# Moving the output-projection product and its PSUM copy to a common slot in the TensorE and ScalarE software pipelines of the linear-attention and batch-norm kernel

A Trainium2 kernel in raw Bass, reviewed for correctness before it was run.

## The reference

~~~python
import numpy as np
import jax
import jax.numpy as jnp
def _softmax(x, axis=-1):
    return jax.nn.softmax(x, axis=axis)
def _gelu(x):
    return jax.nn.gelu(x, approximate=True)
def _silu(x):
    return jax.nn.silu(x)
def _sigmoid(x):
    return jax.nn.sigmoid(x)
def _layernorm(x, axis=-1, eps=1e-05):
    m = jnp.mean(x, axis=axis, keepdims=True)
    v = jnp.var(x, axis=axis, keepdims=True)
    return (x - m) / jnp.sqrt(v + eps)
def _scatter_add(tgt, idx, src, axis=0):
    return tgt.at[idx].add(src)
def _segment_sum(src, seg, n):
    return jax.ops.segment_sum(src, seg, n)
kernel_name = 'mk_conv_seq_d1_conv_nchw512_r4_563306'
def setup_inputs(seed: int=0):
    np.random.seed(seed)
    _w = jnp.asarray
    def _rec_inputs():
        import jax
        import jax.numpy as jnp
        _gk = jax.random.key(seed)
        x = -0.000125 + 0.9999 * jax.random.normal(jax.random.fold_in(_gk, 1), (16, 128, 16, 16), jnp.float32)
        return x
    x = _rec_inputs()
    def _L0_conv_setup():
        import jax, jax.numpy as jnp
        import numpy as np
        B, C, H, W, HEADS = (16, 128, 16, 16, 8)
        EPS = 1e-05
        key = jax.random.key(seed)
        ks = jax.random.split(key, 5)
        s = C ** (-0.5)
        return {'x': jax.random.normal(ks[0], (B, C, H, W), dtype=jnp.float32), 'Wq': jax.random.normal(ks[1], (C, C), dtype=jnp.float32) * s, 'Wk': jax.random.normal(ks[2], (C, C), dtype=jnp.float32) * s, 'Wv': jax.random.normal(ks[3], (C, C), dtype=jnp.float32) * s, 'Wo': jax.random.normal(ks[4], (C, C), dtype=jnp.float32) * s, 'gamma': jnp.ones((C,), dtype=jnp.float32), 'beta': jnp.zeros((C,), dtype=jnp.float32)}
    _L0_conv_all = _L0_conv_setup()
    _L0_conv_in = {k: v for k, v in _L0_conv_all.items() if k in ('Wq', 'Wk', 'Wv', 'Wo', 'gamma', 'beta')}
    del _L0_conv_all
    return {'x': x, 'L0_conv_Wq': _L0_conv_in['Wq'], 'L0_conv_Wk': _L0_conv_in['Wk'], 'L0_conv_Wv': _L0_conv_in['Wv'], 'L0_conv_Wo': _L0_conv_in['Wo'], 'L0_conv_gamma': _L0_conv_in['gamma'], 'L0_conv_beta': _L0_conv_in['beta']}
def reference(x, L0_conv_Wq, L0_conv_Wk, L0_conv_Wv, L0_conv_Wo, L0_conv_gamma, L0_conv_beta):
    import jax
    import jax.numpy as jnp
    def _L0_conv_ref(x, Wq, Wk, Wv, Wo, gamma, beta):
        import jax, jax.numpy as jnp
        import numpy as np
        B, C, H, W, HEADS = (16, 128, 16, 16, 8)
        EPS = 1e-05
        Bb, Cc, Hh, Ww = x.shape
        d = Cc // HEADS
        n = Hh * Ww
        def proj(Wt):
            return jnp.einsum('oc,bchw->bohw', Wt, x).reshape(Bb, HEADS, d, n)
        q = proj(Wq)
        k = proj(Wk)
        v = proj(Wv)
        k = jax.nn.softmax(k, axis=-2)
        context = jnp.einsum('bhdn,bhen->bhde', k, v)
        out = jnp.einsum('bhdn,bhde->bhen', q, context)
        out = out.reshape(Bb, Cc, Hh, Ww)
        out = jnp.einsum('oc,bchw->bohw', Wo, out)
        y = out + x
        mean = jnp.mean(y, axis=(0, 2, 3), keepdims=True)
        var = jnp.var(y, axis=(0, 2, 3), keepdims=True)
        yn = (y - mean) * jax.lax.rsqrt(var + EPS)
        return yn * gamma[None, :, None, None] + beta[None, :, None, None]
    def _gn(v, G=32, eps=1e-05):
        B_, C_, H_, W_ = v.shape
        g = v.reshape(B_, G, C_ // G, H_, W_)
        m = jnp.mean(g, axis=(2, 3, 4), keepdims=True)
        s = jnp.var(g, axis=(2, 3, 4), keepdims=True)
        return ((g - m) / jnp.sqrt(s + eps)).reshape(v.shape)
    def _ln_c(v, eps=1e-06):
        m = jnp.mean(v, axis=1, keepdims=True)
        s = jnp.var(v, axis=1, keepdims=True)
        return (v - m) / jnp.sqrt(s + eps)
    def _ln_t(v, eps=1e-05):
        m = jnp.mean(v, axis=-1, keepdims=True)
        s = jnp.var(v, axis=-1, keepdims=True)
        return (v - m) / jnp.sqrt(s + eps)
    def _to_tokens(v):
        B_, C_, H_, W_ = v.shape
        return v.reshape(B_, C_, H_ * W_).transpose(0, 2, 1)
    def _from_tokens(t, like):
        B_, C_, H_, W_ = like.shape
        return t.transpose(0, 2, 1).reshape(B_, C_, H_, W_)
    x = _L0_conv_ref(x, L0_conv_Wq, L0_conv_Wk, L0_conv_Wv, L0_conv_Wo, L0_conv_gamma, L0_conv_beta)
    return x
_drawn_inputs = setup_inputs
def setup_inputs(seed=0):
    import zlib
    import numpy as np
    out = dict(_drawn_inputs(seed))
    spreads = {'L0_conv_gamma': (1.0, 0.2), 'L0_conv_beta': (0.0, 0.1)}
    factors = {}
    for name, (base, spread) in spreads.items():
        noise = np.random.default_rng([zlib.crc32(name.encode()), seed]).standard_normal(out[name].shape)
        drawn = base * np.exp(spread * noise) if base else spread * noise
        out[name] = jnp.asarray(drawn.astype(out[name].dtype))
    for name, factor in factors.items():
        out[name] = (out[name] * factor).astype(out[name].dtype)
    return out
~~~

## The kernel before

This version passed the check below.

~~~python
from contextlib import ExitStack
import concourse.bass as bass
from concourse import mybir
ALU = mybir.AluOpType
ACT = mybir.ActivationFunctionType
AX = mybir.AxisListType
F32 = mybir.dt.float32
F32R = mybir.dt.float32r
BF16 = mybir.dt.bfloat16
B = 16
C = 128
N = 256
HEADS = 8
D = C // HEADS
CH = N // 128
T = 64
PAIRS = B // 2
PN = 2 * N
EPS = 1e-5
EXTRA = 2
LAST = PAIRS - 1
IN_PSUM = PAIRS - 3
LO_BY_VECTOR = 2
WARM_UP = 7
STORES = [
    (0, 1, [("vector", 0, 1)]),
    (4, 6, [("vector", 4, 6)]),
    (1, 2, [("vector", 1, 2)]),
    (8, 12, [("vector", 8, 10), ("scalar", 10, 12)]),
    (2, 4, [("vector", 2, 4)]),
    (12, 16, [("vector", 12, 14), ("vector", 14, 16)]),
    (6, 8, [("scalar", 6, 8)]),
]
def attention_batchnorm(nc: bass.Bass, x, w, affine, out):
    with ExitStack() as ctx:
        def sb(name, shape, dt=F32):
            return ctx.enter_context(nc.sbuf_tensor(name, shape, dt))
        def ps(name, shape, dt=F32):
            return ctx.enter_context(nc.psum_tensor(name, shape, dt))
        def sem(name):
            return ctx.enter_context(nc.semaphore(name))
        w_sb = sb("w_sb", [C, 4 * C])
        wkv = w_sb[:, 0:2 * C]
        wq = w_sb[:, 2 * C:3 * C]
        woT = w_sb[:, 3 * C:4 * C]
        wkv_hi = sb("wkv_hi", [C, 2 * C], F32R)
        wkv_lo = sb("wkv_lo", [C, 2 * C], F32R)
        same_head = sb("same_head", [C, C])
        head_mask = sb("head_mask", [C, T])
        identity = sb("identity", [C, 2, C], BF16)
        gamma_beta = sb("gamma_beta", [C, 2])
        x_sb = sb("x_sb", [C, PAIRS, PN])
        y_sb = sb("y_sb", [C, PAIRS, PN])
        x_hi = sb("x_hi", [C, PAIRS, PN], F32R)
        x_lo = sb("x_lo", [C, PAIRS, PN], F32R)
        k_max = sb("k_max", [128, PAIRS, 2, CH * HEADS])
        probs = sb("probs", [128, PAIRS, 2 * CH, C])
        k_sum = sb("k_sum", [128, PAIRS, 2, CH * HEADS])
        k_inv = sb("k_inv", [128, PAIRS, 2, CH * HEADS])
        v_sb = sb("v_sb", [128, PAIRS, 2 * CH, C])
        ct_sb = sb("ct_sb", [C, PAIRS, 2, T])
        u_sb = sb("u_sb", [C, PAIRS, 2 * C])
        a_hi = sb("a_hi", [C, PAIRS, 2 * C], F32R)
        a_lo = sb("a_lo", [C, PAIRS, 2 * C], F32R)
        stats = sb("stats", [C, (PAIRS + 1) * 6])
        mean_var = sb("mean_var", [C, 2])
        eps = sb("eps", [C, 1])
        std = sb("std", [C, 1])
        rstd = sb("rstd", [C, 1])
        mean_gamma = sb("mean_gamma", [C, 1])
        scale = sb("scale", [C, 1])
        shift = sb("shift", [C, 1])
        banks = ps("banks", [128, 8, 512])
        def kv_bank(p):
            return 6 if p == EXTRA else 2 * ((p - (p > EXTRA)) % 2)
        def kv_before(p):
            return max((q for q in range(p) if kv_bank(q) == kv_bank(p)), default=None)
        def kv_ps(p):
            return banks[:, kv_bank(p):kv_bank(p) + 2, :].rearrange("n i (g c) -> n (i g) c", g=CH)
        wkv_landed = sem("wkv_landed")
        wqo_landed = sem("wqo_landed")
        affine_landed = sem("affine_landed")
        x_landed = [sem(f"x_landed{i}") for i in range(8)]
        mask_step = sem("mask_step")
        consts_ready = sem("consts_ready")
        w_hi_ready = sem("w_hi_ready")
        w_lo_ready = sem("w_lo_ready")
        x_hi_ready = sem("x_hi_ready")
        x_lo_ready = sem("x_lo_ready")
        first_lo_ready = sem("first_lo_ready")
        kv_ready = sem("kv_ready")
        max_ready = sem("max_ready")
        shift_ready = sem("shift_ready")
        exp_ready = sem("exp_ready")
        sum_ready = sem("sum_ready")
        inv_ready = sem("inv_ready")
        probs_ready = sem("probs_ready")
        v_ready = sem("v_ready")
        ct_ready = sem("ct_ready")
        ct_masked = sem("ct_masked")
        u_ready = sem("u_ready")
        u_copied = sem("u_copied")
        a_ready = sem("a_ready")
        a_hi_ready = sem("a_hi_ready")
        a_lo_ready = sem("a_lo_ready")
        y_ready = sem("y_ready")
        y_copied = sem("y_copied")
        y_counted = sem("y_counted")
        aggregated = sem("aggregated")
        rstd_ready = sem("rstd_ready")
        mean_gamma_ready = sem("mean_gamma_ready")
        affine_ready = sem("affine_ready")
        std_ready = sem("std_ready")
        out_by_vector = sem("out_by_vector")
        out_by_scalar = sem("out_by_scalar")
        stored = sem("stored")
        PIECES = [(0, 1), (1, 2), (2, 4), (4, 6), (6, 8), (8, 10), (10, 12), (12, 16)]
        x_view = x_sb[:, :, :].rearrange("c p (b n) -> c (p b) n", n=N)
        y_view = y_sb[:, :, :].rearrange("c p (b n) -> c (p b) n", n=N)
        def parts(p, alone):
            return [(0, 1), (1, 2)] if p in alone else [(0, 2)]
        def run_slots(*stages):
            for t in range(-8, PAIRS + 8):
                for stage, back, alone, *some in stages:
                    first, end = some or (0, PAIRS)
                    if first <= t - back < end:
                        for lo, hi in parts(t - back, alone):
                            stage(t - back, lo, hi)
        SOFTMAX = (0, 1, LAST)
        CONTEXT = (LAST,)
        def ct_ps(p, lo, hi):
            return banks[:, 3 if (p, lo) == (LAST, 1) else 4, lo * T:hi * T]
        def u_ps(p, lo, hi):
            return banks[:, 1 if (p, lo) == (LAST, 1) else 5, lo * C:hi * C]
        def a_ps(p, lo, hi):
            return banks[:, 4 if (p, lo) == (LAST, 1) else 6, lo * C:hi * C]
        def y_ps(p, lo, hi):
            if p == LAST:
                return banks[:, lo, 0:N]
            return banks[:, 2 if p == IN_PSUM else 7, lo * N:hi * N]
        def y_source(lo, hi):
            if hi <= 2 * IN_PSUM:
                return y_view[:, lo:hi, :]
            if lo == 2 * LAST:
                return banks[:, 0:2, 0:N]
            return y_ps(lo // 2, 0, 2).rearrange("c (b n) -> c b n", n=N)
        block = ctx.enter_context(nc.Block())
        @block.sync
        def _(sp):
            for i, (lo, hi) in enumerate(PIECES):
                sp.dma_start(x_view[:, lo:hi, :], x[:, lo:hi, :]).then_inc(x_landed[i], 16)
                if i == 4:
                    sp.dma_start(w_sb[:, 2 * C:4 * C], w[:, 2 * C:4 * C]).then_inc(wqo_landed, 16)
            sp.dma_start(gamma_beta[:, :], affine).then_inc(affine_landed, 16)
            vector_steps = scalar_steps = 0
            for lo, hi, made_by in STORES:
                for engine, _, _ in made_by:
                    if engine == "vector":
                        vector_steps += 1
                        sp.wait_ge(out_by_vector, vector_steps)
                    else:
                        scalar_steps += 1
                        sp.wait_ge(out_by_scalar, scalar_steps)
                sp.dma_start(out[:, lo:hi, :], y_view[:, lo:hi, :]).then_inc(stored, 16)
            sp.wait_ge(stored, 16 * len(STORES))
        @block.gpsimd
        def _(pool):
            nc.gpsimd.memset(same_head[:, :], 1.0).then_inc(mask_step, 1)
            nc.gpsimd.memset(identity[:, :, :], 0.0).then_inc(mask_step, 1)
            pool.wait_ge(mask_step, 2)
            blocks = same_head[:, :].rearrange("p (h d) -> p h d", d=D)
            nc.gpsimd.affine_select(out=blocks, in_=blocks, compare_op=ALU.is_ge, fill=0.0, base=0,
                                    pattern=[[-D, HEADS], [0, D]], channel_multiplier=1).then_inc(mask_step, 1)
            pool.wait_ge(mask_step, 3)
            nc.gpsimd.affine_select(out=blocks, in_=blocks, compare_op=ALU.is_ge, fill=0.0, base=D - 1,
                                    pattern=[[D, HEADS], [0, D]], channel_multiplier=-1).then_inc(mask_step, 1)
            pool.wait_ge(mask_step, 4)
            nc.gpsimd.tensor_tensor(head_mask[:, :], same_head[:, 0:T], same_head[:, T:2 * T],
                                    ALU.add).then_inc(consts_ready, 1)
            nc.gpsimd.affine_select(out=identity[:, :, :], in_=identity[:, :, :], compare_op=ALU.not_equal,
                                    fill=1.0, base=0, pattern=[[0, 2], [-1, C]],
                                    channel_multiplier=1).then_inc(consts_ready, 1)
            def split_lo(p, lo, hi):
                px = slice(lo * N, hi * N)
                pool.wait_ge(x_hi_ready, 2 * p + hi)
                nc.gpsimd.tensor_tensor(x_lo[:, p, px], x_sb[:, p, px], x_hi[:, p, px].bitcast(F32),
                                        ALU.subtract).then_inc(x_lo_ready, hi - lo)
            def normalise(p, lo, hi):
                pool.wait_ge(inv_ready, 2 * p + hi)
                inv = k_inv[:, p, lo:hi, :].rearrange("n i (g o) -> n (i g) o", o=1)
                heads = probs[:, p, CH * lo:CH * hi].rearrange("n g (h d) -> n (g h) d", d=D)
                nc.gpsimd.tensor_tensor(heads, heads, inv.to_broadcast([128, (hi - lo) * CH * HEADS, D]),
                                        ALU.mult).then_inc(probs_ready, hi - lo)
            run_slots((normalise, -2, SOFTMAX), (split_lo, -6, SOFTMAX, LO_BY_VECTOR, PAIRS))
        @block.scalar
        def _(act):
            act.dma_start(w_sb[:, 0:2 * C], w[:, 0:2 * C]).then_inc(wkv_landed, 16)
            def split_hi(p, lo, hi):
                for i, (first, end) in enumerate(PIECES):
                    if 2 * p + lo <= first < 2 * p + hi:
                        act.wait_ge(x_landed[i], 16)
                px = slice(lo * N, hi * N)
                nc.scalar.activation(x_hi[:, p, px], x_sb[:, p, px], ACT.Copy).then_inc(x_hi_ready, hi - lo)
            def exponentials(p, lo, hi):
                act.wait_ge(shift_ready, 2 * p + hi)
                chunks = probs[:, p, CH * lo:CH * hi]
                nc.scalar.activation(chunks, chunks, ACT.Exp).then_inc(exp_ready, hi - lo)
            def copy_values(p, lo, hi):
                act.wait_ge(shift_ready, 2 * p + hi)
                chunks = slice(CH * lo, CH * hi)
                nc.scalar.activation(v_sb[:, p, chunks], kv_ps(p)[:, chunks, C:2 * C],
                                     ACT.Copy).then_inc(v_ready, hi - lo)
            def copy_u(p, lo, hi):
                act.wait_ge(u_ready, 2 * p + hi)
                nc.scalar.activation(u_sb[:, p, lo * C:hi * C], u_ps(p, lo, hi), ACT.Copy).then_inc(u_copied, hi - lo)
            def split_a_hi(p, lo, hi):
                act.wait_ge(a_ready, 2 * p + hi)
                nc.scalar.activation(a_hi[:, p, lo * C:hi * C], a_ps(p, lo, hi), ACT.Copy
                                     ).then_inc(a_hi_ready, hi - lo)
            def copy_y(p, lo, hi):
                act.wait_ge(y_ready, 2 * p + hi)
                nc.scalar.activation(y_sb[:, p, :], y_ps(p, lo, hi), ACT.Copy).then_inc(y_copied, hi - lo)
            run_slots((exponentials, 0, SOFTMAX), (copy_values, 0, SOFTMAX), (split_hi, -4, SOFTMAX),
                      (split_a_hi, 3, CONTEXT), (copy_y, 4, CONTEXT, 0, IN_PSUM), (copy_u, 2, CONTEXT))
            act.wait_ge(aggregated, 1)
            nc.scalar.activation(std[:, :], mean_var[:, 1:2], ACT.Sqrt, bias=eps[:, 0:1]).then_inc(std_ready, 1)
            act.wait_ge(affine_ready, 2)
            for engine, lo, hi in (step for _, _, made_by in STORES for step in made_by):
                if engine == "scalar":
                    nc.scalar.activation(y_view[:, lo:hi, :], y_source(lo, hi), ACT.Identity,
                                         bias=shift[:, 0:1], scale=scale[:, 0:1]).then_inc(out_by_scalar, 1)
        @block.vector
        def _(dve):
            nc.vector.memset(eps[:, :], EPS)
            dve.wait_ge(wkv_landed, 16)
            nc.vector.tensor_copy(wkv_hi[:, :], wkv).then_inc(w_hi_ready, 1)
            dve.wait_ge(w_hi_ready, 1)
            nc.vector.tensor_tensor(wkv_lo[:, :], wkv, wkv_hi[:, :].bitcast(F32), ALU.subtract).then_inc(w_lo_ready, 1)
            def split_lo(p, lo, hi):
                dve.wait_ge(x_hi_ready, 2 * p + hi)
                px = slice(lo * N, hi * N)
                nc.vector.tensor_tensor(x_lo[:, p, px], x_sb[:, p, px], x_hi[:, p, px].bitcast(F32),
                                        ALU.subtract).then_inc(first_lo_ready, hi - lo)
            def keys(p, lo, hi):
                return kv_ps(p)[:, CH * lo:CH * hi, 0:C].rearrange("n g (h d) -> n g h d", d=D)
            def largest_keys(p, lo, hi):
                dve.wait_ge(kv_ready, 2 * p + hi)
                nc.vector.tensor_reduce(k_max[:, p, lo:hi, :], keys(p, lo, hi), AX.X, ALU.max
                                        ).then_inc(max_ready, hi - lo)
            def shift_keys(p, lo, hi):
                dve.wait_ge(max_ready, 2 * p + hi)
                largest = k_max[:, p, lo:hi, :].rearrange("n i (g h o) -> n (i g) h o", g=CH, o=1)
                nc.vector.tensor_tensor(probs[:, p, CH * lo:CH * hi].rearrange("n g (h d) -> n g h d", d=D),
                                        keys(p, lo, hi), largest.to_broadcast([128, (hi - lo) * CH, HEADS, D]),
                                        ALU.subtract).then_inc(shift_ready, hi - lo)
            def sum_heads(p, lo, hi):
                dve.wait_ge(exp_ready, 2 * p + hi)
                nc.vector.tensor_reduce(k_sum[:, p, lo:hi, :],
                                        probs[:, p, CH * lo:CH * hi].rearrange("n g (h d) -> n (g h) d", d=D),
                                        AX.X, ALU.add).then_inc(sum_ready, hi - lo)
            def invert_sums(p, lo, hi):
                dve.wait_ge(sum_ready, 2 * p + hi)
                nc.vector.reciprocal(k_inv[:, p, lo:hi, :], k_sum[:, p, lo:hi, :]).then_inc(inv_ready, hi - lo)
            def mask_context(p, lo, hi):
                dve.wait_ge(ct_ready, 2 * p + hi)
                if p == 0:
                    dve.wait_ge(consts_ready, 2)
                mask = head_mask[:, :].rearrange("e (o d) -> e o d", o=1).to_broadcast([C, hi - lo, T])
                nc.vector.tensor_tensor(ct_sb[:, p, lo:hi], ct_ps(p, lo, hi).rearrange("e (b d) -> e b d", b=hi - lo),
                                        mask, ALU.mult).then_inc(ct_masked, hi - lo)
            def split_a_lo(p, lo, hi):
                dve.wait_ge(a_hi_ready, 2 * p + hi)
                nc.vector.tensor_tensor(a_lo[:, p, lo * C:hi * C], a_ps(p, lo, hi),
                                        a_hi[:, p, lo * C:hi * C].bitcast(F32),
                                        ALU.subtract).then_inc(a_lo_ready, hi - lo)
            def count_y(p, lo, hi):
                if p < IN_PSUM:
                    dve.wait_ge(y_copied, 2 * p + hi)
                    y = y_sb[:, p, :]
                else:
                    dve.wait_ge(y_ready, 2 * p + hi)
                    y = y_ps(p, lo, hi)
                nc.vector.bn_stats(stats[:, (p + lo) * 6:(p + lo + 1) * 6], y).then_inc(y_counted, 1)
            run_slots((split_lo, -1, SOFTMAX, 0, LO_BY_VECTOR), (largest_keys, 0, SOFTMAX),
                      (mask_context, 3, CONTEXT), (shift_keys, 0, SOFTMAX, 0, 2),
                      (shift_keys, 0, SOFTMAX, 3, PAIRS), (sum_heads, 1, SOFTMAX), (split_a_lo, 4, CONTEXT),
                      (invert_sums, 1, SOFTMAX), (shift_keys, 0, SOFTMAX, 2, 3), (count_y, 5, CONTEXT))
            dve.wait_ge(y_counted, PAIRS + 1)
            nc.vector.bn_aggr(mean_var[:, :], stats[:, :]).then_inc(aggregated, 1)
            dve.wait_ge(aggregated, 1)
            dve.wait_ge(affine_landed, 16)
            nc.vector.tensor_tensor(mean_gamma[:, :], mean_var[:, 0:1], gamma_beta[:, 0:1],
                                    ALU.mult).then_inc(mean_gamma_ready, 1)
            dve.wait_ge(std_ready, 1)
            nc.vector.reciprocal(rstd[:, :], std[:, :]).then_inc(rstd_ready, 1)
            dve.wait_ge(rstd_ready, 1)
            nc.vector.tensor_tensor(scale[:, :], rstd[:, :], gamma_beta[:, 0:1], ALU.mult).then_inc(affine_ready, 1)
            dve.wait_ge(mean_gamma_ready, 1)
            nc.vector.scalar_tensor_tensor(out=shift[:, :], in0=mean_gamma[:, :], scalar=rstd[:, 0:1],
                                           in1=gamma_beta[:, 1:2], op0=ALU.mult, op1=ALU.subtract,
                                           reverse1=True).then_inc(affine_ready, 1)
            dve.wait_ge(affine_ready, 2)
            for engine, lo, hi in (step for _, _, made_by in STORES for step in made_by):
                if engine == "vector":
                    nc.vector.tensor_scalar(y_view[:, lo:hi, :], y_source(lo, hi), scale[:, 0:1], shift[:, 0:1],
                                            ALU.mult, ALU.add).then_inc(out_by_vector, 1)
        @block.tensor
        def _(pe):
            def project(p, lo, hi):
                if p == 0:
                    pe.wait_ge(w_hi_ready, 1)
                for image in range(lo, hi):
                    pe.wait_ge(x_hi_ready, 2 * p + hi)
                    q = kv_before(p)
                    if q is not None:
                        pe.wait_ge(v_ready, 2 * q + (image + 1 if q in SOFTMAX else 2))
                    def pass_over(xs, ws, start, stop):
                        for g in range(CH * image, CH * image + CH):
                            last = nc.tensor.matmul(kv_ps(p)[:, g, :], xs[:, p, g * 128:(g + 1) * 128], ws[:, :],
                                                    start=start and g == CH * image, stop=stop, skip_group_check=True)
                        return last
                    pass_over(x_hi, wkv_hi, True, False)
                    if p == 0:
                        pe.wait_ge(w_lo_ready, 1)
                    pass_over(x_hi, wkv_lo, False, False)
                    if p < LO_BY_VECTOR:
                        pe.wait_ge(first_lo_ready, 2 * p + hi)
                    else:
                        pe.wait_ge(x_lo_ready, 2 * (p - LO_BY_VECTOR) + hi)
                    pass_over(x_lo, wkv_hi, False, True).then_inc(kv_ready, 1)
            def context(p, lo, hi):
                pe.wait_ge(probs_ready, 2 * p + hi)
                pe.wait_ge(v_ready, 2 * p + hi)
                if p >= 1:
                    pe.wait_ge(ct_masked, 2 * p)
                for image in range(lo, hi):
                    ct = ct_ps(p, lo, hi)[:, (image - lo) * T:(image - lo + 1) * T]
                    for g in range(CH):
                        for t in range(0, C, T):
                            last = nc.tensor.matmul(ct[t:t + T, :], v_sb[:, p, image * CH + g, t:t + T],
                                                    probs[:, p, image * CH + g, t:t + T], start=(g == 0),
                                                    stop=(g == CH - 1), tile_position=(0, t), skip_group_check=True)
                last.then_inc(ct_ready, hi - lo)
            def times_wo(p, lo, hi):
                if p == 0:
                    pe.wait_ge(wqo_landed, 16)
                pe.wait_ge(ct_masked, 2 * p + hi)
                if p >= 1:
                    pe.wait_ge(u_copied, 2 * p)
                for image in range(lo, hi):
                    u = u_ps(p, lo, hi)[:, (image - lo) * C:(image - lo + 1) * C]
                    for t in range(0, C, T):
                        last = nc.tensor.matmul(u[t:t + T, :], ct_sb[t:t + T, p, image, :], woT[t:t + T, :],
                                                start=True, stop=True, tile_position=(t, t), skip_group_check=True)
                last.then_inc(u_ready, hi - lo)
            def times_wq(p, lo, hi):
                if p == 0:
                    pe.wait_ge(consts_ready, 2)
                    pe.wait_ge(v_ready, 2 * (EXTRA + 1))
                else:
                    pe.wait_ge(a_lo_ready, 2 * p)
                if (p, lo) == (LAST, 1):
                    pe.wait_ge(ct_masked, 2 * LAST + 1)
                nc.tensor.matmul(a_ps(p, lo, hi), identity[:, 0, :], identity[:, lo:hi, :].rearrange("c b o -> c (b o)"),
                                 start=True, stop=False)
                pe.wait_ge(u_copied, 2 * p + hi)
                nc.tensor.matmul(a_ps(p, lo, hi), wq, u_sb[:, p, lo * C:hi * C], start=False, stop=True
                                 ).then_inc(a_ready, hi - lo)
            def apply(p, lo, hi):
                pe.wait_ge(a_hi_ready, 2 * p + hi)
                if p in (IN_PSUM, LAST):
                    pe.wait_ge(v_ready, 2 * PAIRS)
                elif p >= 1:
                    pe.wait_ge(y_copied, 2 * min(p, IN_PSUM))
                def pass_over(a, xs, start, stop):
                    for image in range(lo, hi):
                        y = y_ps(p, image, image + 1)
                        last = nc.tensor.matmul(y, a[:, p, image * C:(image + 1) * C], xs[:, p, image * N:(image + 1) * N],
                                                start=start and image == lo, stop=stop, skip_group_check=True)
                    return last
                pass_over(a_hi, x_hi, True, False)
                pass_over(a_hi, x_lo, False, False)
                pe.wait_ge(a_lo_ready, 2 * p + hi)
                last = pass_over(a_lo, x_hi, False, True)
                last.then_inc(y_ready, hi - lo)
            zeros = nc.const_aps.tensor(0.0, [128, 128], F32)
            for _ in range(WARM_UP):
                nc.tensor.matmul(banks[:, 7, 0:128], zeros, zeros, start=True, stop=True)
            run_slots((project, 0, SOFTMAX), (times_wo, 4, CONTEXT, 0, 1), (context, 3, CONTEXT),
                      (times_wq, 4, CONTEXT), (apply, 5, CONTEXT), (times_wo, 3, CONTEXT, 1, PAIRS))
def kernel(x, L0_conv_Wq, L0_conv_Wk, L0_conv_Wv, L0_conv_Wo, L0_conv_gamma, L0_conv_beta):
    import numpy as np
    import concourse.bacc as bacc
    from concourse.bass_utils import run_bass_kernel_spmd
    x = np.asarray(x)
    shape = x.shape
    arrays = {
        "x_dram": np.ascontiguousarray(x.reshape(B, C, N).transpose(1, 0, 2)),
        "w_dram": np.concatenate([np.asarray(L0_conv_Wk).T, np.asarray(L0_conv_Wv).T,
                                  np.asarray(L0_conv_Wq), np.asarray(L0_conv_Wo).T], axis=1),
        "affine_dram": np.stack([np.asarray(L0_conv_gamma), np.asarray(L0_conv_beta)], axis=1),
    }
    nc = bacc.Bacc("TRN2", target_bir_lowering=False, num_devices=1)
    args = [nc.dram_tensor(n, a.shape, mybir.dt.from_np(a.dtype), kind="ExternalInput").ap()
            for n, a in arrays.items()]
    args.append(nc.dram_tensor("out_dram", (C, B, N), F32, kind="ExternalOutput").ap())
    attention_batchnorm(nc, *args)
    result = run_bass_kernel_spmd(nc, [arrays], core_ids=[0])
    return result.results[0]["out_dram"].transpose(1, 0, 2).reshape(shape)
~~~

## The change

The change makes the `times_wo` schedule uniform. Every image pair now multiplies its masked context by Wo at slot `p + 4`, ahead of the next pair's context, so the separate entry for pair 0 goes away. ScalarE's `copy_u` moves one slot later, beside `split_a_hi` and before `copy_y`, to match the later time at which `u_ready` rises. TensorE should then have projection work to run while VectorE masks the context, so ScalarE should spend less time waiting on `u_ready`.

~~~diff
--- before.py
+++ after.py
@@ -220,9 +220,9 @@
             def copy_y(p, lo, hi):
                 act.wait_ge(y_ready, 2 * p + hi)
                 nc.scalar.activation(y_sb[:, p, :], y_ps(p, lo, hi), ACT.Copy).then_inc(y_copied, hi - lo)
             run_slots((exponentials, 0, SOFTMAX), (copy_values, 0, SOFTMAX), (split_hi, -4, SOFTMAX),
-                      (split_a_hi, 3, CONTEXT), (copy_y, 4, CONTEXT, 0, IN_PSUM), (copy_u, 2, CONTEXT))
+                      (split_a_hi, 3, CONTEXT), (copy_u, 3, CONTEXT), (copy_y, 4, CONTEXT, 0, IN_PSUM))
             act.wait_ge(aggregated, 1)
             nc.scalar.activation(std[:, :], mean_var[:, 1:2], ACT.Sqrt, bias=eps[:, 0:1]).then_inc(std_ready, 1)
             act.wait_ge(affine_ready, 2)
             for engine, lo, hi in (step for _, _, made_by in STORES for step in made_by):
@@ -385,10 +385,10 @@
                 last.then_inc(y_ready, hi - lo)
             zeros = nc.const_aps.tensor(0.0, [128, 128], F32)
             for _ in range(WARM_UP):
                 nc.tensor.matmul(banks[:, 7, 0:128], zeros, zeros, start=True, stop=True)
-            run_slots((project, 0, SOFTMAX), (times_wo, 4, CONTEXT, 0, 1), (context, 3, CONTEXT),
-                      (times_wq, 4, CONTEXT), (apply, 5, CONTEXT), (times_wo, 3, CONTEXT, 1, PAIRS))
+            run_slots((project, 0, SOFTMAX), (times_wo, 4, CONTEXT), (context, 3, CONTEXT),
+                      (times_wq, 4, CONTEXT), (apply, 5, CONTEXT))
 def kernel(x, L0_conv_Wq, L0_conv_Wk, L0_conv_Wv, L0_conv_Wo, L0_conv_gamma, L0_conv_beta):
     import numpy as np
     import concourse.bacc as bacc
     from concourse.bass_utils import run_bass_kernel_spmd
~~~

## The check

The check is the build for the chip, then a run in the instruction-level simulator with its race detector on. The run must end, and the outputs must be finite and agree with the reference within bounds. The ways it can end:

A. it passes
B. a data race: two accesses to the same memory (SBUF, PSUM or DRAM) that nothing orders, a PSUM bank conflict among them
C. a semaphore race: a wait that different increments can meet, or an increment or clear that is not ordered with a wait and can change what the wait sees
D. deadlock or hang: instructions wait on each other for ever, whether the build finds the cycle, the simulator stops, or the run times out
E. NaN or inf turns up in an output or on the way
F. wrong values: finite, but they differ from the reference by more than the check allows
G. a read of memory that was never written or still holds another tile's data, or an access out of bounds
H. the build refuses the kernel: no space, an operand or instruction that the hardware rules do not allow, or a check of the builder such as low-precision accumulation
I. the chip stops the program with an error

## The review, before the run

The diff alters only the order of stages on TensorE and ScalarE. No wait, increment, bank or shape changes. The risk is therefore whether the new in-order streams still satisfy the existing waits. `run_slots` calls `stage(t - back, ...)` in listed order, so pair p of a stage with offset `back` is issued in slot `p + back`.

**ScalarE order (least trusted).** Before, `copy_u` had offset 2 and `split_a_hi` offset 3, so `copy_u(0)` was issued in slot 2 and `split_a_hi(0)` in slot 3. Now both have offset 3, and the list reads `(split_a_hi, 3, CONTEXT), (copy_u, 3, CONTEXT)`. In slot 3 ScalarE issues `exponentials(3)`, `copy_values(3)`, `split_hi(7)`, `split_a_hi(0)`, then `copy_u(0)`.

- `split_a_hi(0, 0, 2)` begins with `act.wait_ge(a_ready, 2 * p + hi)`, that is `a_ready >= 2`.
- The only increment of `a_ready` is on the second matmul of `times_wq`. For pair 0 it adds 2.
- That matmul stands behind `pe.wait_ge(u_copied, 2 * p + hi)`, that is `u_copied >= 2`.
- The only increment of `u_copied` is in `copy_u`, and `copy_u(0)` is the instruction queued behind the blocked wait on ScalarE.

ScalarE waits for TensorE, which waits for a later instruction of ScalarE. Both semaphores start at 0 and nothing else raises them, so the cycle is closed. It does not depend on timing.

**Do the engines reach it?**
- ScalarE: `exponentials(3)` needs `shift_ready >= 8`. VectorE reaches `shift_keys(3)` in slot 3 after `mask_context(0)`, which needs only `context(0)` from TensorE slot 3.
- TensorE slot 4: `project(4)` needs `v_ready` of pair 1, `times_wo(0)` needs `ct_masked >= 2`, and `context(1)` needs the probabilities of pair 1. All of these arrive. `times_wq(0)` passes `v_ready >= 6`, issues the identity matmul into bank 6, and stops at `u_copied >= 2`.
- VectorE slot 4: it passes `mask_context(1)`, `shift_keys(4)` and `sum_heads(3)`, then stops in `split_a_lo(0)` on `a_hi_ready >= 2`.
- GpSimd: `normalise(3)` waits for `invert_sums(3)`, which is behind that stop.
- SP waits for `out_by_vector`, which never rises.

All five streams stop and no output is stored.

**TensorE order, checked alone.** `times_wo(p)` in slot `p + 4` precedes `context(p + 1)` and `times_wq(p)`. Its waits on VectorE and ScalarE, `ct_masked >= 2p + hi` and, for `p >= 1`, `u_copied >= 2p`, refer to earlier work. The move would be sound if `copy_u(p)` still preceded `split_a_hi(p)` on ScalarE.

**Races before the stop.** For pair 0 the TensorE order through `times_wq(0)` is unchanged: `project(4)`, `times_wo(0)`, `context(1)`, `times_wq(0)`.
- Bank 4 (`ct_ps`) is reused by `context(1)` only after `pe.wait_ge(ct_masked, 2 * p)`.
- Bank 5 (`u_ps`) has one writer so far, `times_wo(0)`.
- Bank 6 passes from the keys and values of pair 2 to `a_ps` behind `v_ready >= 6`. `copy_values(2)` itself follows `shift_ready`, so the VectorE reads are finished too.

Nothing new is unordered before the hang.

**Semaphores.** Each count has one incrementing engine and rises in pair order. The `parts` splits agree: `CONTEXT` stages split only the last pair, and `hi - lo` sums to 2 per pair.

**Shapes, dtypes, build rules, uninitialised reads, numerics.** The instructions are the ones that passed before. No stage reads data that its semaphore does not cover.

A: 1%, B: 1%, C: 0.5%, D: 96.5%, E: 0.2%, F: 0.3%, G: 0.2%, H: 0.2%, I: 0.1%

Forecast: D

## The result

The version deadlocked.

~~~text
DeadlockException: Deadlock detected!
simulate(): machine quiescent with 5 timeline(s) still parked — deadlock:
  core 0 I-112: parked on SemWait { wait: SyncWait { sync_type: semaphore, id: 123, ant_name: Some("inv_ready"), wait_mode: sem_ge_imm, wait_value: Some(8), wait_reg: None }, receive_overhead_ns: 8 }
  core 0 I-174: parked on SemWait { wait: SyncWait { sync_type: semaphore, id: 130, ant_name: Some("a_ready"), wait_mode: sem_ge_imm, wait_value: Some(2), wait_reg: None }, receive_overhead_ns: 4 }
  core 0 I-315: parked on SemWait { wait: SyncWait { sync_type: semaphore, id: 131, ant_name: Some("a_hi_ready"), wait_mode: sem_ge_imm, wait_value: Some(2), wait_reg: None }, receive_overhead_ns: 11 }
  core 0 I-549: parked on SemWait { wait: SyncWait { sync_type: semaphore, id: 129, ant_name: Some("u_copied"), wait_mode: sem_ge_imm, wait_value: Some(2), wait_reg: None }, receive_overhead_ns: 12 }
  core 0 I-63: parked on SemWait { wait: SyncWait { sync_type: semaphore, id: 141, ant_name: Some("out_by_vector"), wait_mode: sem_ge_imm, wait_value: Some(1), wait_reg: None }, receive_overhead_ns: 0 }
  Core 0: ACT waits for PE, PE waits for ACT.
  Core 0: ACT is stuck at I-174 (EventSemaphore, just before kernel.py:218): a_ready (Sem130) is 0 and must be >= 2. PE I-550 (Matmult, kernel.py:367) would add 2, but comes 1 instruction after I-549, where PE is stuck; 8 more instructions would add to it.
  Core 0: PE is stuck at I-549 (EventSemaphore, just before kernel.py:367): u_copied (Sem129) is 0 and must be >= 2. ACT I-177 (Activation, kernel.py:215) would add 2, but comes 3 instructions after I-174, where ACT is stuck; 8 more instructions would add to it.
  Core 0: SP is stuck at I-63 (DMACopy, kernel.py:164): out_by_vector (Sem141) is 0 and must be >= 1. DVE I-415 (TensorScalarPtr, kernel.py:305) would add 1, but comes 73 instructions after I-315, where DVE is stuck; 6 more instructions would add to it.
  Core 0: PL is stuck at I-112 (EventSemaphore, just before kernel.py:192): inv_ready (Sem123) is 6 and must be >= 8. DVE I-318 (Reciprocal, kernel.py:263) would add 2, but comes 3 instructions after I-315, where DVE is stuck; 5 more instructions would add to it.
  Core 0: DVE is stuck at I-315 (EventSemaphore, just before kernel.py:273): a_hi_ready (Sem131) is 0 and must be >= 2. ACT I-175 (Activation, kernel.py:218) would add 2, but comes 1 instruction after I-174, where ACT is stuck; 8 more instructions would add to it.
~~~

## The repair

A later version passed the same check. Against the failing version:

~~~diff
--- before.py
+++ after.py
@@ -220,8 +220,8 @@
             def copy_y(p, lo, hi):
                 act.wait_ge(y_ready, 2 * p + hi)
                 nc.scalar.activation(y_sb[:, p, :], y_ps(p, lo, hi), ACT.Copy).then_inc(y_copied, hi - lo)
-            run_slots((exponentials, 0, SOFTMAX), (copy_values, 0, SOFTMAX), (split_hi, -4, SOFTMAX),
-                      (split_a_hi, 3, CONTEXT), (copy_u, 3, CONTEXT), (copy_y, 4, CONTEXT, 0, IN_PSUM))
+            run_slots((exponentials, 0, SOFTMAX), (copy_values, 0, SOFTMAX), (copy_u, 3, CONTEXT),
+                      (split_a_hi, 3, CONTEXT), (split_hi, -4, SOFTMAX), (copy_y, 4, CONTEXT, 0, IN_PSUM))
             act.wait_ge(aggregated, 1)
             nc.scalar.activation(std[:, :], mean_var[:, 1:2], ACT.Sqrt, bias=eps[:, 0:1]).then_inc(std_ready, 1)
             act.wait_ge(affine_ready, 2)
~~~

## Why

**The fault.** It lies in the new stage list on ScalarE: `(split_a_hi, 3, CONTEXT), (copy_u, 3, CONTEXT)`. `run_slots` issues stages of one slot in listed order, so with equal offsets `split_a_hi(p)` comes before `copy_u(p)` for every pair. Previously `copy_u` had offset 2, so `copy_u(0)` was issued in slot 2 and `split_a_hi(0)` in slot 3.

**Positions in code order.**
- ScalarE: the wait before `split_a_hi`'s activation is I-174, that activation is I-175, and `copy_u`'s activation is I-177.
- TensorE: I-549 is the wait in front of `times_wq`'s second matmul, and I-550 is that matmul. The identity matmul precedes both.

These are pair 0. `a_ready`, `u_copied` and `a_hi_ready` each have nine increments: one for each of pairs 0 to 6, and two for pair 7, which `CONTEXT` splits. The tool names one pending increment and "8 more" for each, with the value at 0, so the named one is the first.

**The cycle.** ScalarE stops at I-174, where `a_ready (Sem130) is 0 and must be >= 2`. I-550 would raise it, but TensorE stops just ahead of it at I-549, where `u_copied (Sem129) is 0 and must be >= 2`. I-177 would raise that, but it stands three instructions behind I-174. The tool says the same: "ACT waits for PE, PE waits for ACT."

**The other three streams are consequences.** VectorE stops at I-315 in `split_a_lo(0)`, waiting for the `a_hi_ready` of I-175. GpSimd stops in `normalise(3)`, which needs 2·3 + 2 = 8 from `inv_ready`. The value is 6, from pairs 0, 1 and 2, and the next reciprocal, I-318, is three instructions behind I-315. SP waits for the first `out_by_vector`, which VectorE never reaches.

**The repair.** The passing version lists `(copy_u, 3, CONTEXT)` before `(split_a_hi, 3, CONTEXT)`. `copy_u(0)` then no longer stands behind its pair's `a_ready` wait; its own wait is on `u_ready`, which `times_wo(0)` raises before `times_wq(0)` on TensorE. `u_copied` reaches 2, I-550's counterpart runs, and `split_a_hi(0)` gets its `a_ready`. This cures the fault: within a pair, the back edge from `a_ready` to `u_copied` on ScalarE is gone, and no wait was weakened or removed.

**What has nothing to do with it.** The repair also moves `split_hi` behind `split_a_hi`. The two share only slot 3, where `split_hi(7)` now follows pair 0's stages. `split_hi` waits only on `x_landed`, and in the failing version it was already ahead of the blocked wait, so moving it alone could not break the cycle. The TensorE list with `(times_wo, 4, CONTEXT)` is untouched by the repair and passes with it, so that half of the change was not the fault. The later place of `copy_y` is kept as well; it follows both stages in the failing and in the repaired list.

**Not settled.** Swapping only `copy_u` and `split_a_hi`, with `split_hi` left in place, should suffice by the code, but was not run. Keeping `copy_u` at offset 2 with the new TensorE list was not run either. No timing is shown, so whether the new schedule is faster is unknown.

## On a chip

It would hang a chip too: by the code, each of the two engines waits for a semaphore that only a later instruction of the other raises, and no timing can release them. The Trainium skill's page "Debugging Trainium Hangs" lists an unsatisfiable set of semaphore waits as a cause of kernel hangs and describes the execution timeout that follows. No chip run is shown.

## The review in hindsight

The review was right, in letter and in mechanism. The deciding step was to write out ScalarE's slot 3, "`split_a_hi(0)`, then `copy_u(0)`", and then follow `a_ready` back to the `times_wq` matmul that waits for `u_copied`. It also predicted all five stopping points, including `normalise(3)` on GpSimd and `split_a_lo(0)` on VectorE, and the tool's values match.

It cleared the TensorE half separately, saying the move "would be sound if `copy_u(p)` still preceded `split_a_hi(p)` on ScalarE". The repair keeps that TensorE list and passes.

One small slip: it says `mask_context(0)` "needs only `context(0)` from TensorE slot 3", but for pair 0 the code also has `dve.wait_ge(consts_ready, 2)`. GpSimd meets that wait before its slots begin, so the forecast does not change.

## What to carry to other kernels

When a software-pipeline stage moves to another slot, write out each engine's issue order for one pair, its neighbours and any pair that is split, and check it against the chain of waits across engines. For a given pair, two stages of one engine that share an offset are issued in the order in which the list has them. If one stage depends on the other through another engine, the producer must be listed first. When several engines are parked, look for the engines, two or more, that wait for each other in a ring; the rest may only be starved behind them.
